# A change to a kernel

A Trainium2 kernel in raw Bass. Each change is traced through the code before it is run; then its result is given, and at the end why.

## The inputs

From the reference program:

~~~python
kernel_name = 'mk_macaron_d1_jaxref_r8_9a9d88'
~~~

The reference program's inputs, by name, type and shape:

~~~text
L0_attn_X: float32 [16, 256, 256]
L0_attn_Wq: float32 [256, 512]
L0_attn_Wk: float32 [256, 256]
L0_attn_Wv: float32 [256, 256]
L0_attn_Wo: float32 [512, 256]
L0_ffn_w_norm: float32 [256]
L0_ffn_w_router: float32 [256, 32]
L0_ffn_w_gate: float32 [32, 256, 176]
L0_ffn_w_up: float32 [32, 256, 176]
L0_ffn_w_down: float32 [32, 176, 256]
L0_ffn_sw_gate: float32 [256, 704]
L0_ffn_sw_up: float32 [256, 704]
L0_ffn_sw_down: float32 [704, 256]
L0_ffn_w_shared_gate: float32 [256, 1]
~~~

## The kernel

This version passes the check below. Parts that the changes do not touch are left out, as marked.

~~~python
from contextlib import ExitStack
import numpy as np
import concourse.bass as bass
from concourse import mybir
ACT = mybir.ActivationFunctionType
ALU = mybir.AluOpType
AX = mybir.AxisListType
F32 = mybir.dt.float32
F32R = mybir.dt.float32r
BF16 = mybir.dt.bfloat16
I32 = mybir.dt.int32
U32 = mybir.dt.uint32
NT = 32
NB = 8
D = 256
E = 32
F = 176
FS = 704
ROW = 264
TRASH = 4096
WEC = 1216
WSC = 1408
class Queue:
    def __init__(self, sem, tokens):
        self.sem, self.tokens, self.items, self.count, self.seen = sem, tokens, [], 0, {}
    def wait(self, keys):
        for key in keys:
            sem, value = self.tokens[key]
            if self.seen.get(sem, 0) < value:
                self.items.append((sem, value))
                self.seen[sem] = value
    def __call__(self, build, wait=(), done=None):
        self.wait(wait)
        if done is None:
            self.items.append((build, None, 0))
        else:
            self.count += 1
            self.tokens[done] = (self.sem, self.count)
            self.items.append((build, self.sem, 1))
    def dma(self, build, wait, done, slot):
        self.wait(wait)
        slot[1] += 16
        self.tokens[done] = (slot[0], slot[1])
        self.items.append((build, slot[0], 16))
    def emit(self, engine):
        for item in self.items:
            if len(item) == 2:
                engine.wait_ge(*item)
            else:
                build, sem, step = item
# ... lines 51 to 71 stand in the diff
    sem = lambda name: top.enter_context(nc.semaphore(name))
    PE, DVE, ACTQ, POOL, SP = (Queue(sem("done_" + n), T) for n in ("pe", "dve", "act", "pool", "sp"))
    def slot(name):
# ... lines 75 to 82 stand in the diff
    NF = 2
    rows_d = [dram(f"rows{f}", [TRASH + 128, ROW]) for f in range(NF)]
    acc_d = [[dram(f"acc{f}_{i}", [TRASH + 128, D]) for i in range(2)] for f in range(NF)]
    ht_d = [dram(f"ht{f}", [NB, 128, 2 * 512]) for f in range(NF)]
    sh_d = [dram(f"sh{f}", [4096, D]) for f in range(NF)]
    x2_d = dram("x2", [4096, D])
# ... lines 89 to 95 stand in the diff
    tri = sb("tri", [128, 128], BF16)
    ones = sb("ones", [128, 128], BF16)
    cols = sb("cols", [128, 2])
    wnb = sb("wnb", [128, D])
    wrt = sb("wrt", [128, 2, 64])
    zero = sb("zero", [128, ROW])
    wsh = sb("wsh", [128, 2, WSC], F32R)
    wsl = sb("wsl", [128, 2, WSC], F32R)
    wdh = sb("wdh", [128, 6, D], F32R)
    wdl = sb("wdl", [128, 6, D], F32R)
    sg = sb("sg", [128, NT])
    hf = [sb(f"hf{i}", [128, 2, 512]) for i in range(1)]
# ... lines 108 to 119 stand in the diff
    st = sb("st", [128, 4, 6])
    mv = sb("mv", [128, 4, 2])
    a8 = sb("a8", [128, 2, 4])
    y8 = sb("y8", [128, 2, 4])
# ... lines 124 to 136 left out
    pk = sb("pk", [128, 4, 4])
    am = sb("am", [128, 16, 128], BF16)
    ohx = sb("ohx", [128, 2, 4, 4, 32], BF16)
    lst = sb("lst", [128, 2, 32])
# ... lines 141 to 146 stand in the diff
    gr = [sb(f"gr{i}", [128, ROW]) for i in range(3)]
    gh = [sb(f"gh{i}", [128, 256], F32R) for i in range(2)]
    gl = [sb(f"gl{i}", [128, 256], F32R) for i in range(2)]
    w4 = [sb(f"w4{i}", [128, 4]) for i in range(2)]
    w1 = [sb(f"w1{i}", [128, 1]) for i in range(4)]
    ea = [sb(f"ea{i}", [128, F]) for i in range(2)]
# ... lines 153 to 201 stand in the diff
    load("wsd", stage[:, 2 * WSC:], wsd, "wsd")
    for n, (dst, src) in enumerate([(ident, ident_d), (stagec[0], iota_d), (iotae, iotae_d), (stagec[1], tri_d),
                                    (cols, cols_d)]):
        load("const", dst[:, :], src, "const")
# ... lines 206 to 208 left out
    ACTQ(lambda e: e.activation(wsh[:, :, :].rearrange("p c n -> p (c n)"), stage[:, 0:2 * WSC], ACT.Copy),
         ["ws"], "wsh")
    ACTQ(lambda e: e.activation(wdh[:, :, :].rearrange("p c n -> p (c n)"), stage[:, 2 * WSC:], ACT.Copy),
         ["wsd"], "wdh")
    DVE(lambda e: e.tensor_tensor(wsl[:, :, :].rearrange("p c n -> p (c n)"), stage[:, 0:2 * WSC],
# ... lines 214 to 218 left out
    DVE(lambda e: e.tensor_copy(tri[:, :], stagec[1][:, :]), [], "tri")
    DVE.wait(["tri"])
    PE.wait(["const", "wsl", "wdl", "tri"])
    POOL.wait(["const", "tri"])
    SP.wait(["tri", "zero"])
    def zero_rows(key, dst, n, cols_):
        src = zero[:, 0:cols_].unsqueeze(1).to_broadcast([128, n, cols_])
        SP.dma(lambda e: e.dma_start(dst.rearrange("(t p) d -> p t d", p=128), src), [], key, slot("z_" + key))
    def pre(f, b, src):
        i = b % 2
        X_, W_, H_, S_ = xt[i], rw[i], htf[i], sc[i]
# ... lines 230 to 236 stand in the diff
            SP.dma(lambda e: e.dma_start(X_[:, :, :], src["x"][512 * b:512 * b + 512, :].rearrange(
                "(j p) d -> p j d", p=128)), wait, k("x"), slot(f"x{i}"))
        @step(1)
        def _():
# ... lines 241 to 245 left out
            DVE(lambda e: e.tensor_scalar(a8[:, 1, :], mv[:, :, 1], 1.0 + 1e-6, 1e-11, op0=ALU.mult, op1=ALU.add),
# ... lines 247 to 259 left out
        def _():
# ... lines 261 to 279 left out
        def _():
# ... lines 281 to 289 left out
        def _():
# ... lines 291 to 306 left out
        def _():
# ... lines 308 to 323 left out
        def _():
# ... lines 325 to 354 left out
        def _():
# ... lines 356 to 378 left out
        def _():
# ... lines 380 to 388 left out
            else:
                DVE(lambda e: e.tensor_tensor(lst[:, :, :].rearrange("p a n -> p (a n)"), bank[:, 7, 0:64],
                                              lst[:, :, :].rearrange("p a n -> p (a n)"), op=ALU.add),
                    [k("lst"), ("list", f, b - 1)], k("list"))
            R["bank", 7] = [k("list")]
        return steps
    def indices(f):
        def fn():
            k = lambda name: (name, f)
            DVE(lambda e: e.tensor_scalar(ixa[:, :], lst[:, 0, :], 0.0, cols[:, 1:2], op0=ALU.is_equal, op1=ALU.mult),
                [("list", f, NB - 1)], k("ixa"))
            DVE(lambda e: e.scalar_tensor_tensor(ixb[:, :], lst[:, 1, :], 128.0, lst[:, 0, :], op0=ALU.mult,
                                                 op1=ALU.add), [], k("ixb"))
# ... lines 402 to 410 stand in the diff
                   [("ht", f, b)] + free(("hf", 0)), ("hf", f, b), slot("hf0"))
        def split(b):
            i = b % 2
            for c in range(2):
                ACTQ(lambda e, c=c: e.activation(hh[i][:, c, :], hf[0][:, c, :], ACT.Copy),
                     [("hf", f, b)] + free(("hh", i)), ("hh", f, b, c))
                DVE(lambda e, c=c: e.tensor_tensor(hl[i][:, c, :], hf[0][:, c, :], hh[i][:, c, :], op=ALU.subtract),
# ... lines 418 to 430 left out
        def up(b, p):
            def fn():
                i, s3 = p % 2, (6 * b + p) % 3
                k = lambda name: (name, f, b, p)
                S_, H3, L3 = sa[i], ah[s3], al[s3]
                ng = products(b, p, 256 * p, "gate")
                if p < 5:
                    ACTQ(lambda e: e.activation(S_[:, :], bank[:, ng, :], ACT.Silu), [k("gate")] + free(("sa", i)),
                         k("silu"))
                    R["bank", ng] = [k("silu")]
                    nu = products(b, p, 256 * p + 128, "up")
                    DVE(lambda e: e.tensor_tensor(S_[:, :], S_[:, :], bank[:, nu, :], op=ALU.mult),
                        [k("up"), k("silu")], k("a"))
                    R["bank", nu] = [k("a")]
                    ACTQ(lambda e: e.activation(H3[:, :], S_[:, :], ACT.Copy), [k("a")] + free(("ah", s3)), k("ah"))
                    DVE(lambda e: e.tensor_tensor(L3[:, :], S_[:, :], H3[:, :], op=ALU.subtract),
                        [k("ah")] + free(("ah", s3)), k("al"))
                else:
                    ACTQ(lambda e: e.activation(S_[0:64, :], bank[0:64, ng, :], ACT.Silu),
                         [k("gate")] + free(("sa", i)), k("silu"))
                    DVE(lambda e: e.tensor_tensor(S_[0:64, :], S_[0:64, :], bank[64:128, ng, :], op=ALU.mult),
                        [k("silu")], k("a"))
                    R["bank", ng] = [k("a")]
                    ACTQ(lambda e: e.activation(H3[0:64, :], S_[0:64, :], ACT.Copy), [k("a")] + free(("ah", s3)),
                         k("ah"))
                    DVE(lambda e: e.tensor_tensor(H3[64:128, :], S_[0:64, :], H3[0:64, :], op=ALU.subtract),
                        [k("ah")] + free(("ah", s3)), k("al"))
                R["sa", i] = [k("al"), k("ah")]
                if p == 5:
                    R["hh", b % 2] = [k("gate")]
            return fn
        def down(b, p):
            def fn():
                s3 = (6 * b + p) % 3
                H3, L3 = ah[s3], al[s3]
                for j in range(4):
                    o = bank[:, 3 + j // 2, 256 * (j % 2):256 * (j % 2) + 256]
                    tok = slice(128 * j, 128 * j + 128)
                    if p < 5:
                        terms = [(H3[:, tok], wdh[:, p, :]), (H3[:, tok], wdl[:, p, :]), (L3[:, tok], wdh[:, p, :])]
                    else:
                        terms = [(H3[:, tok], wdh[:, 5, :]), (H3[0:64, tok], wdl[0:64, 5, :])]
# ... lines 473 to 495 left out
        def finish(b, j, t, o):
# ... lines 497 to 502 left out
            DVE(lambda e: e.scalar_tensor_tensor(so[j][:, :], o, sg[:, t:t + 1], av[i][:, 0, :], op0=ALU.mult,
                                                 op1=ALU.add), [("down", f, b, 5, j | 1), ("avs", f, t), ("sg", f, b)]
                + free(("so", j)), ("so", f, t))
            R["av", i] = [("so", f, t)]
            SP.dma(lambda e: e.dma_start(sink[128 * t:128 * t + 128, :], so[j][:, :]), [("so", f, t)],
                   ("out", f, t), slot(f"so{j}"))
            R["so", j] = [("out", f, t)]
        def prep(b):
            def fn():
                fetch(b)
                split(b)
            return fn
# ... lines 515 to 530 stand in the diff
            def fn(e):
                i, (lo, hi) = e % 2, PART[n]
                SP.dma(lambda q: q.dma_start(wf[i][:, lo:hi], we[e][:, lo:hi]), free(("wf", i, n)), ("wf", f, e, n),
                       slot(f"wf{i}_{n}"))
# ... lines 535 to 541 stand in the diff
        def split_w(n):
            def fn(e):
                i, (lo, hi) = e % 2, PART[n]
                ACTQ(lambda q: q.activation(wh[i][:, lo:hi], wf[i][:, lo:hi], ACT.Copy),
                     [("wf", f, e, n)] + free(("wh", i, n)), ("wh", f, e, n))
                DVE(lambda q: q.tensor_tensor(wl[i][:, lo:hi], wf[i][:, lo:hi], wh[i][:, lo:hi], op=ALU.subtract),
                    [("wh", f, e, n)] + free(("wh", i, n)), ("wl", f, e, n))
                R["wf", i, n] = [("wl", f, e, n)]
            return fn
        def rows_T(e):
# ... lines 552 to 567 left out
        def gate_up(e):
# ... lines 569 to 578 left out
            ACTQ(lambda q: q.activation(ea[i][:, :], bank[:, GU, 0:F], ACT.Silu), [k("gu")] + free(("ea", i)),
                 k("es"))
            DVE(lambda q: q.tensor_tensor(ea[i][:, :], ea[i][:, :], bank[:, GU, F:2 * F], op=ALU.mult),
                [k("es")], k("ea"))
            R["bank", GU] = [k("ea")]
            R["wh", i, 0] = [k("gu")]
# ... lines 585 to 602 stand in the diff
            terms = []
            for a, w in ((eh, wh), (eh, wl), (el, wh)):
                terms.append((a[i][:, 0:128], w[i][:, 704:960]))
                terms.append((a[i][0:48, 128:256], w[i][0:48, 960:1216]))
            for m, (a, w) in enumerate(terms):
                PE(lambda q, a=a, w=w, m=m: q.matmul(bank[:, YB, 0:256], a, w, start=(m == 0), stop=(m == 5)),
                   [k("el"), ("wl", f, e, 1)] + (free(("bank", YB)) if m == 0 else []), k("y") if m == 5 else None)
            R["eh", i] = [k("y")]
            R["wh", i, 1] = [k("y")]
            ACTQ(lambda q: q.activation(ye[y][:, :], bank[:, YB, 0:256], ACT.Copy, scale=w1[y][:, :]),
                 [k("y"), k("w1")] + free(("ye", y)), k("ye"))
            R["bank", YB] = [k("ye")]
            R["w1", y] = [k("ye")]
            wait = [k("ye")]
            if e >= 2:
                wait.append(("add", f, e - 2))
            else:
                wait += [("acc", f, b) for b in range(NB)] + ["z_acc%d_0" % f, "z_acc%d_1" % f]
            POOL.dma(lambda q: q.indirect_dma_start(acc_d[f][e % 2], bass.IndirectOffsetOnAxis(ap=idx[:, e:e + 1],
                                                                                               axis=0),
                                                    ye[y][:, :], None, compute_op=ALU.add), wait, k("add"),
                     slot(f"add{e % 2}"))
            R["ye", y] = [k("add")]
# ... lines 626 to 640 stand in the diff
            SP.dma(lambda e, a=a: e.dma_start(av[i][:, a, :], acc_d[f][a][128 * t:128 * t + 128, :]),
                   [("adds", f), ("adds0", f)] + free(("av", i)), ("av", f, t, a), slot(f"av{i}_{a}"))
        SP.dma(lambda e: e.dma_start(so[j][:, :], sh_d[f][128 * t:128 * t + 128, :]),
               [("sh", f, t)] + free(("so", j)), ("shl", f, t), slot(f"so{j}"))
        POOL(lambda e: e.tensor_tensor(av[i][:, 0, :], av[i][:, 0, :], av[i][:, 1, :], op=ALU.add),
             [("av", f, t, 0), ("av", f, t, 1)], ("avs", f, t))
        DVE(lambda e: e.tensor_tensor(so[j][:, :], so[j][:, :], av[i][:, 0, :], op=ALU.add),
            [("avs", f, t), ("shl", f, t)], ("sum", f, t))
        R["av", i] = [("sum", f, t)]
# ... lines 650 to 689 stand in the diff
                "(j p) d -> p j d", p=128)), [("sh", 0, t) if partial(n) else ("out", 0, t) for t in (2 * n, 2 * n + 1)]
                + free(("xa", i)), ("xa", n), slot(f"xa{i}"))
            if partial(n):
                for a in range(2):
                    SP.dma(lambda e, a=a: e.dma_start(ax[a][:, :, :], acc_d[0][a][256 * n:256 * n + 256, :].rearrange(
                        "(j p) d -> p j d", p=128)), [("adds", 0), ("adds0", 0)] + free(("ax", a)), ("ax", n, a),
                        slot(f"ax{a}"))
        def norm(n):
            i = n % 4
            k = lambda name: (name, n)
            X_ = xa[i]
# ... lines 701 to 729 left out
        def hT(n):
# ... lines 731 to 742 left out
        PASS = [(0, 0), (1, 0), (0, 1)]
        def value(n):
# ... lines 745 to 753 left out
            ACTQ(lambda e: e.activation(vv[i][:, :, :], bank[:, 5, :].rearrange("p (t n) -> p t n", t=2), ACT.Copy),
                 [k("vp")] + free(("vv", i)), k("v"))
            R["bank", 5] = [k("v")]
        def unit(n, u, bk):
            k = lambda name: (name, n, u)
            w, x = (wqh, wql), (hth, htl)
            for h in range(2):
                for m, (a, b, c) in enumerate([(a, b, c) for a, b in PASS for c in range(2)]):
                    PE(lambda e, h=h, m=m, a=a, b=b, c=c: e.matmul(
# ... lines 763 to 769 stand in the diff
                                          op=ALU.mult), [k("qp"), "cs"] + free(("t1", i)), k("t1"))
            DVE(lambda e: e.scalar_tensor_tensor(t2[:, 0, :], P_[:, 1, :], -1.0, sin, op0=ALU.mult, op1=ALU.mult),
                free("t2"), k("t2a"))
            DVE(lambda e: e.tensor_tensor(t2[:, 1, :], P_[:, 0, :], sin, op=ALU.mult), free("t2"), k("t2"))
            R["bank", bk] = [k("t2")]
            POOL(lambda e: e.tensor_tensor(t1[i][:, :, :], t1[i][:, :, :], t2[:, :, :], op=ALU.add), [k("t2")],
                 k("rot"))
            R["t2"] = [k("rot")]
            Q_ = qhl[i]
            DVE(lambda e: e.tensor_copy(Q_[:, 0, :, :], t1[i][:, :, :]), [k("rot")] + free(("qhl", i)), k("qh"))
# ... lines 780 to 788 stand in the diff
            if u == 2:
                i, name, parts = n % 2, "ks", ((0, 32, 0, 32), (32, 96, 0, 64))
                dst = ks[i]
            else:
                i, name, parts = u, "qs", ((0, 64, 0, 64), (64, 96, 0, 32))
                dst = qs[i]
            for lo, hi, a, b in parts:
                SP.dma(lambda e, lo=lo, hi=hi, a=a, b=b: e.dma_start(
                    dst[lo:hi, :, :].rearrange("p h n -> p (h n)").bitcast(F32), src[a:b, :]),
                    [("qk", n, u)] + free((name, i)), ("stk", n, u), slot(f"{name}{i}"))
            R["qk", n % 2, u] = [("stk", n, u)]
        def scores(n, m):
            k = lambda name: (name, n, m)
            g, K_, Q_, P_ = m // 2, ks[n % 2], qs[m // 2], pp[(4 * n + m) % 2]
# ... lines 803 to 822 left out
            for b in range(3):
# ... lines 824 to 827 left out
                POOL(lambda e, v_=v_, pat=pat: e.affine_select(out=v_, in_=v_, pattern=pat, compare_op=ALU.is_ge,
                                                               fill=0.0, base=0, channel_multiplier=-1),
                     [k("exp")], k("p"))
        def pv(n, m):
            k = lambda name: (name, n, m)
            g, V_, P_ = m // 2, vv[n % 2], pp[(4 * n + m) % 2]
            for part in range(2):
                for what in ("y", "s"):
                    for v in range(2):
                        kv = 2 * m + v
                        j = kv % 4
                        if what == "y":
                            q, bk, l = 32 * j, 3, V_[:, part, 32 * kv:32 * kv + 32]
                        else:
                            q, bk, l = 32 * ((j + 2) % 4), 4, onec[:, g, :]
                        if part == 0:
                            o, r_ = bank[q:q + 32, bk, :], P_[:, 2 * v, :]
# ... lines 845 to 848 left out
                        else:
                            o = bank[q:q + 32, bk, :].rearrange("p (r n) -> p r n", r=2)[:, :, 128:256]
                            r_ = P_[:, 1, 256 * v:256 * v + 256].rearrange("p (r n) -> p r n", r=2)
                            first = False
                        PE(lambda e, o=o, l=l, r_=r_, first=first, part=part, what=what: e.matmul(
                            o, l, r_, start=first, stop=(part == 1), skip_group_check=True),
# ... lines 855 to 888 stand in the diff
        def scale_y(n, g):
            k = lambda name: (name, n, g)
# ... lines 891 to 957 stand in the diff
        for n, (s, v) in enumerate(DS.values()):
            T["lastd", n] = (s, v)
# ... lines 960 to 992 stand in the diff
            PE.emit(e)
        @block.vector
        def _(e):
            DVE.emit(e)
        @block.scalar
        def _(e):
            ACTQ.emit(e)
        @block.gpsimd
        def _(e):
            POOL.emit(e)
        @block.sync
        def _(e):
            SP.emit(e)
            for s, value in DS.values():
                e.wait_ge(s, value)
    top.close()
def layouts(inputs):
# ... lines 1010 to 1033 left out
    wqkv = np.concatenate([u.transpose(0, 2, 1).reshape(D, 256) for u in units] + [g["L0_attn_Wv"]], 1)
    wqkv = wqkv.reshape(2, 128, 1024).transpose(1, 0, 2).reshape(128, -1)
    wo = g["L0_attn_Wo"].reshape(2, 4, 2, 32, D).transpose(1, 3, 0, 2, 4).reshape(128, 4 * D)
    p = np.arange(128)
    tri = (p[:, None] < p[None, :]).astype(f32)
# ... lines 1039 to 1053 left out
def kernel(**inputs):
# ... lines 1055 to 1058 left out
    for name, a in layouts(inputs).items():
        a = np.ascontiguousarray(a)
        arrays[f"in_{name}_dram"] = a
        args.append(nc.dram_tensor(f"in_{name}_dram", a.shape, mybir.dt.from_np(a.dtype), kind="ExternalInput").ap())
# ... lines 1063 to 1066 left out
~~~

## The check

Each version is built for the chip and then run in the instruction-level simulator with its race detector on. The run must end, and the outputs must be finite and agree with the reference within bounds. A version can fail by a data race, a semaphore race, a deadlock, NaN or inf, wrong values, a read of memory that it has not written, or a refusal by the build. The simulator fills memory that was never written with NaN and refuses most reads of bytes that still belong to an earlier tile. The race detector takes semaphore waits and drains, with what follows from them, as order. Queue order serves between TensorE's matmuls and transposes, except in the row-tile case below; on another engine it does not order a compute instruction's write after an earlier compute instruction's read, whatever the distance. It also counts as data races, when nothing orders them, two engines on one PSUM bank and 32-partition quadrant, reads included; two matmuls from different row tiles of one tiling mode into one bank and quadrant; and two Pool instructions in which different Q7 cores both read or both write the same 16 partitions, the cores being counted from each operand's start partition. A wait on an engine's compute instruction covers its earlier compute instructions. Most reads of SBUF or PSUM bytes last written under another tensor's name are refused, padding included.

## Change 1, to the kernel above

~~~diff
--- before.py
+++ after.py
@@ -51,21 +51,20 @@
                 ins = build(engine)
                 if sem is not None:
                     ins.then_inc(sem, step)
-def merge(*lists):
-    tagged = []
-    for n, steps in enumerate(lists):
-        total = sum(w for w, _ in steps) or 1.0
-        at = 0.0
-        for w, fn in steps:
-            tagged.append(((at + 0.5 * w) / total, n, len(tagged), w, fn))
-            at += w
-    tagged.sort(key=lambda s: s[:3])
-    return [(w, fn) for _, _, _, w, fn in tagged]
-def run(steps):
-    for _, fn in steps:
-        fn()
+def schedule(timed, filler):
+    timed = sorted(((due, n, cost, fn) for n, (due, cost, fn) in enumerate(timed)), key=lambda x: x[:2])
+    now, order, f = 0.0, [], 0
+    for due, _, cost, fn in timed:
+        while now < due and f < len(filler) and filler[f][0] < due:
+            start, c, g = filler[f]
+            now = max(now, start) + c
+            order.append(g)
+            f += 1
+        now = max(now, due if cost else now) + cost
+        order.append(fn)
+    return order + [g for _, _, g in filler[f:]]
 def macaron_kernel(nc, X, ws, wsd, we, wr, wnorm, wqkv, wo, ident_d, iota_d, iotae_d, tri_d, cols_d,
-                   sel_d, cs_d, out):
+                   sel_d, cs_d, out, only=None, F0=4.0, PP=12.5, E0=140.0, EP=3.8, A0=270.0, AP_=17.2, QW=200.0):
     T, R, DS = {}, {}, {}
     top = ExitStack()
     bank = top.enter_context(nc.psum_tensor("banks", [128, 8, 512], F32))
@@ -75,8 +74,6 @@
         if name not in DS:
             DS[name] = [sem("dma_" + name), 0]
         return DS[name]
-    def alloc(ctx):
-        return lambda name, shape, dt=F32: ctx.enter_context(nc.sbuf_tensor(name, shape, dt))
     def free(res):
         return R.get(res, [])
     dram = lambda name, shape: nc.dram_tensor("d_" + name, shape, F32, kind="Internal").ap()
@@ -89,7 +86,15 @@
     qk_d = [[dram(f"qk{i}_{u}", [2 * 32 * 8 * 256]) for u in range(3)] for i in range(2)]
     sm_d = [dram(f"sm{i}", [2, 4, 512]) for i in range(2)]
     rc_d = [dram(f"rc{i}", [2, 4096]) for i in range(2)]
-    sb = alloc(top)
+    class Region:
+        def __init__(self, base):
+            self.base = self.at = base
+        def __call__(self, name, shape, dt=F32):
+            size = int(np.prod(shape[1:])) * (2 if dt == BF16 else 4)
+            t = nc.alloc_sbuf_tensor_at(name, shape, dt, offset=self.at)
+            self.at += (size + 31) // 32 * 32
+            return t
+    sb = Region((nc.sbuf_base + 31) // 32 * 32)
     ident = sb("ident", [128, 128])
     iota = sb("iota", [128, 128], BF16)
     iotae = sb("iotae", [128, 32])
@@ -108,12 +113,12 @@
     hh = [sb(f"hh{i}", [128, 2, 512], F32R) for i in range(2)]
     hl = [sb(f"hl{i}", [128, 2, 512], F32R) for i in range(2)]
     sa = [sb(f"sa{i}", [128, 512]) for i in range(2)]
+    so = [sb(f"so{i}", [128, D]) for i in range(4)]
+    av = [sb(f"av{i}", [128, 2, D]) for i in range(2)]
+    base_b = sb.at
     ah = [sb(f"ah{i}", [128, 512], F32R) for i in range(3)]
     al = [sb(f"al{i}", [128, 512], F32R) for i in range(3)]
-    so = [sb(f"so{i}", [128, D]) for i in range(4)]
-    av = [sb(f"av{i}", [128, 2, D]) for i in range(2)]
-    fctx = ExitStack()
-    sb = alloc(fctx)
+    base_c = sb.at
     xt = [sb(f"xt{i}", [128, 4, D]) for i in range(2)]
     rw = [sb(f"rw{i}", [128, 4, ROW]) for i in range(2)]
     htf = [sb(f"htf{i}", [128, 2, 512]) for i in range(2)]
@@ -141,6 +146,8 @@
     ixa = sb("ixa", [128, 32])
     ixb = sb("ixb", [128, 32])
     idx = sb("idx", [128, 32], U32)
+    base_d = max(sb.at, base_c + 36864)
+    sb = Region(base_d)
     wf = [sb(f"wf{i}", [128, WEC]) for i in range(2)]
     wh = [sb(f"wh{i}", [128, WEC], F32R) for i in range(2)]
     wl = [sb(f"wl{i}", [128, WEC], F32R) for i in range(2)]
@@ -153,49 +160,53 @@
     eh = [sb(f"eh{i}", [128, 256], F32R) for i in range(2)]
     el = [sb(f"el{i}", [128, 256], F32R) for i in range(2)]
     ye = [sb(f"ye{i}", [128, D]) for i in range(4)]
-    fctx.close()
-    wctx = ExitStack()
-    stage = alloc(wctx)("stage", [128, 2 * WSC + 6 * D])
-    stagec = [alloc(wctx)(f"stagec{i}", [128, 128]) for i in range(2)]
-    wctx.close()
-    actx = ExitStack()
-    sb = alloc(actx)
+    base_e = max(sb.at, base_d + 45056)
+    sb = Region(base_b)
+    yu = [[sb(f"yu{i}_{g}", [128, 512]) for g in range(2)] for i in range(2)]
+    sm = sb("sm", [128, 512])
+    rcb = sb("rcb", [16, 512], F32R)
+    assert sb.at <= base_c
+    sb = Region(base_c)
     wqh = sb("wqh", [128, 2, 1024], F32R)
     wql = sb("wql", [128, 2, 1024], F32R)
+    qhl = [sb(f"qhl{i}", [128, 2, 2, 256], F32R) for i in range(2)]
+    t1 = [sb(f"t1{i}", [128, 2, 256]) for i in range(2)]
+    t2 = sb("t2", [128, 2, 256])
+    hn = sb("hn", [128, 2, D])
+    hth = sb("hth", [128, 2, 256], F32R)
+    htl = sb("htl", [128, 2, 256], F32R)
+    assert sb.at <= base_d
+    sb = Region(base_d)
+    ks = [sb(f"ks{i}", [96, 8, 256], F32R) for i in range(2)]
+    qs = [sb(f"qs{i}", [96, 8, 256], F32R) for i in range(2)]
+    xa = [sb(f"xa{i}", [128, 2, D]) for i in range(4)]
+    ax = [sb(f"ax{i}", [128, 2, D]) for i in range(2)]
+    assert sb.at <= base_e
+    sb = Region(base_e)
     woh = sb("woh", [128, 4, D], F32R)
     wol = sb("wol", [128, 4, D], F32R)
-    with ExitStack() as wctx:
-        astage = alloc(wctx)("astage", [128, 3072])
-    ks = [sb(f"ks{i}", [96, 8, 256], F32R) for i in range(2)]
-    qs = [sb(f"qs{i}", [96, 8, 256], F32R) for i in range(2)]
     cs = sb("cs", [128, 2, 256])
     selw = sb("selw", [16, 2, 128])
     selr = sb("selr", [16, 2, 128], F32R)
     onec = sb("onec", [128, 2, 32])
-    xa = [sb(f"xa{i}", [128, 2, D]) for i in range(4)]
-    ax = [sb(f"ax{i}", [128, 2, D]) for i in range(2)]
-    hn = sb("hn", [128, 2, D])
-    hth = sb("hth", [128, 2, 256], F32R)
-    htl = sb("htl", [128, 2, 256], F32R)
+    base_g = sb.at
+    vv = [sb(f"vv{i}", [128, 2, 256]) for i in range(2)]
+    pp = [sb(f"pp{i}", [128, 3, 512]) for i in range(2)]
+    yh = [sb(f"yh{i}", [128, 512], F32R) for i in range(2)]
+    yl = [sb(f"yl{i}", [128, 512], F32R) for i in range(2)]
     ast = sb("ast", [128, 2, 6])
     amv = sb("amv", [128, 2, 2])
     a2 = sb("a2", [128, 2])
     y2 = sb("y2", [128, 2])
     t2_ = sb("t2_", [128, 2])
     nm2 = [sb(f"nm2{i}", [128, 2, 2]) for i in range(2)]
-    t1 = [sb(f"t1{i}", [128, 2, 256]) for i in range(2)]
-    t2 = sb("t2", [128, 2, 256])
-    qhl = [sb(f"qhl{i}", [128, 2, 2, 256], F32R) for i in range(2)]
-    vv = [sb(f"vv{i}", [128, 2, 256]) for i in range(2)]
-    pp = [sb(f"pp{i}", [128, 3, 512]) for i in range(2)]
-    yu = [sb(f"yu{i}", [128, 512]) for i in range(2)]
-    yh = [sb(f"yh{i}", [128, 512], F32R) for i in range(2)]
-    yl = [sb(f"yl{i}", [128, 512], F32R) for i in range(2)]
-    sm = sb("sm", [128, 512])
     rc = [sb(f"rc{i}", [128, 32]) for i in range(2)]
     rhl = [sb(f"rhl{i}", [128, 2, 32], F32R) for i in range(2)]
-    rcb = sb("rcb", [16, 512], F32R)
-    actx.close()
+    print("sbuf end", sb.at, nc.sbuf_usable_end)
+    sb = Region(base_g)
+    stage = sb("stage", [128, 2 * WSC + 6 * D])
+    stagec = [sb(f"stagec{i}", [128, 128]) for i in range(2)]
+    astage = Region(base_g)("astage", [128, 3072])
     def load(key, dst, src, name):
         SP.dma(lambda e: e.dma_start(dst, src), [], key, slot(name))
     load("ws", stage[:, 0:2 * WSC], ws, "ws")
@@ -230,7 +241,7 @@
         k = lambda name: (name, f, b)
         steps = []
         def step(w):
-            return lambda fn: steps.append((w, fn))
+            return steps.append
         @step(0.1)
         def _():
             wait = free(("xt", i)) + [(n, f, b) for n in src["ready"] if (n, f, b) in T]
@@ -402,9 +413,9 @@
             DVE(lambda e: e.scalar_tensor_tensor(idx[:, :], ixb[:, :], -1.0, ixa[:, :], op0=ALU.add, op1=ALU.add),
                 [k("ixb")] + free("idx"), k("idx"))
             R["lst"] = [k("idx")]
-        return [(0.1, fn)]
-    def shared(f, held, sink):
-        steps, lag = [], []
+        return fn
+    def shared(f, held, sink, ready):
+        steps = []
         seq = [0]
         def fetch(b):
             SP.dma(lambda e: e.dma_start(hf[0][:, :, :].rearrange("p c n -> p (c n)"), ht_d[f][b]),
@@ -515,16 +526,16 @@
         todo = [(b, p) for b in range(NB) for p in range(6)]
         for n, (b, p) in enumerate(todo):
             if b == 0 and p == 0:
-                steps.append((0.1, prep(0)))
-            steps.append((2.6 if p < 5 else 1.3, up(b, p)))
+                steps.append((ready(0), 0.0, prep(0)))
+            steps.append((ready(b), 2.6 if p < 5 else 1.3, up(b, p)))
             if p == 2 and b + 1 < NB:
-                steps.append((0.0, prep(b + 1)))
+                steps.append((ready(b + 1), 0.0, prep(b + 1)))
             if n >= 2:
-                steps.append((1.3, down(*todo[n - 2])))
-        steps.append((1.3, down(*todo[-2])))
-        steps.append((1.3, down(*todo[-1])))
+                steps.append((0.0, 1.3, down(*todo[n - 2])))
+        steps.append((0.0, 1.3, down(*todo[-2])))
+        steps.append((0.0, 1.3, down(*todo[-1])))
         return steps
-    def experts(f):
+    def experts(f, start, period):
         GU, TT, YB = 5, 6, 7
         PART = ((0, 704), (704, WEC))
         def fetch_w(n):
@@ -535,7 +546,7 @@
             return fn
         def fetch_g(e):
             g = e % 3
-            deps = [("rows", f, b) for b in range(NB)] + ["z_rows"] if e == 0 else []
+            deps = [("rows", f, b) for b in range(NB)] + ["z_rows%d" % f] if e == 0 else []
             POOL.dma(lambda q: q.indirect_dma_start(gr[g][:, :], None, rows_d[f],
                                                     bass.IndirectOffsetOnAxis(ap=idx[:, e:e + 1], axis=0)),
                      [("idx", f)] + deps + free(("gr", g)), ("gr", f, e), slot(f"gr{g}"))
@@ -585,18 +596,18 @@
         def act_T(e):
             i = e % 2
             k = lambda name: (name, f, e)
-            PE(lambda q: q.transpose(bank[:, TT, 256:384], ea[i][:, 0:128], ident[:, :]),
-               [k("ea")] + free(("bank", TT)), k("eT0"))
-            PE(lambda q: q.transpose(bank[0:48, TT, 384:512], ea[i][:, 128:176], ident[:, :]), [], k("eT"))
+            PE(lambda q: q.transpose(bank[:, YB, 256:384], ea[i][:, 0:128], ident[:, :]),
+               [k("ea")] + free(("bank", YB)), k("eT0"))
+            PE(lambda q: q.transpose(bank[0:48, YB, 384:512], ea[i][:, 128:176], ident[:, :]), [], k("eT"))
             R["ea", i] = [k("eT")]
-            ACTQ(lambda q: q.activation(eh[i][:, 0:128], bank[:, TT, 256:384], ACT.Copy), [k("eT")] + free(("eh", i)),
+            ACTQ(lambda q: q.activation(eh[i][:, 0:128], bank[:, YB, 256:384], ACT.Copy), [k("eT")] + free(("eh", i)),
                  k("eh0"))
-            ACTQ(lambda q: q.activation(eh[i][0:48, 128:256], bank[0:48, TT, 384:512], ACT.Copy), [], k("eh"))
-            DVE(lambda q: q.tensor_tensor(el[i][:, 0:128], bank[:, TT, 256:384], eh[i][:, 0:128], op=ALU.subtract),
+            ACTQ(lambda q: q.activation(eh[i][0:48, 128:256], bank[0:48, YB, 384:512], ACT.Copy), [], k("eh"))
+            DVE(lambda q: q.tensor_tensor(el[i][:, 0:128], bank[:, YB, 256:384], eh[i][:, 0:128], op=ALU.subtract),
                 [k("eh")] + free(("eh", i)), k("el0"))
-            DVE(lambda q: q.tensor_tensor(el[i][0:48, 128:256], bank[0:48, TT, 384:512], eh[i][0:48, 128:256],
+            DVE(lambda q: q.tensor_tensor(el[i][0:48, 128:256], bank[0:48, YB, 384:512], eh[i][0:48, 128:256],
                                           op=ALU.subtract), [k("eh")], k("el"))
-            R["bank", TT] = [k("el")]
+            R["bank", YB] = [k("el")]
         def down(e):
             i, y = e % 2, e % 4
             k = lambda name: (name, f, e)
@@ -626,15 +637,9 @@
             if e == E - 1:
                 T["adds", f] = T["add", f, e]
                 T["adds0", f] = T["add", f, e - 1]
-        stages = [(0, 0.0, fetch_w(0)), (1, 0.0, fetch_g), (2, 0.1, split_w(0)), (2, 0.0, fetch_w(1)),
-                  (3, 0.3, rows_T), (4, 0.9, gate_up), (4, 0.1, split_w(1)), (5, 0.3, act_T), (6, 0.7, down)]
-        steps = []
-        for s in range(E + 7):
-            for off, w, fn in reversed(stages):
-                e = s - off
-                if 0 <= e < E:
-                    steps.append((w, lambda fn=fn, e=e: fn(e)))
-        return steps
+        stages = [(-10.5, 0.0, fetch_w(0)), (-7.0, 0.0, fetch_w(1)), (-7.0, 0.0, fetch_g), (-4.0, 0.0, split_w(0)),
+                  (0.0, 0.0, split_w(1)), (0.0, 0.25, rows_T), (2.0, 0.9, gate_up), (4.8, 0.2, act_T), (6.8, 0.6, down)]
+        return [(start + period * e + off, cost, lambda fn=fn, e=e: fn(e)) for e in range(E) for off, cost, fn in stages]
     def combine(f, t, sink):
         i, j = t % 2, t % 4
         for a in range(2):
@@ -650,40 +655,34 @@
         SP.dma(lambda e: e.dma_start(sink[128 * t:128 * t + 128, :], so[j][:, :]), [("sum", f, t)],
                ("out", f, t), slot(f"so{j}"))
         R["so", j] = [("out", f, t)]
-    def ffn(f, src, held, sink, phase_a):
-        sh = shared(f, held, sink)
-        pres = [pre(f, b, src) for b in range(NB)]
-        order = []
-        for s in range(NB + 2):
-            plan = [(s - 2, (7,)), (s - 1, (3,)), (s, (0, 1)), (s - 1, (4,)), (s - 2, (8,)), (s, (2,)), (s - 1, (5, 6))]
-            for b, which in plan:
-                if 0 <= b < NB:
-                    order += [pres[b][x] for x in which]
-        at, cut = 0.0, []
-        total = sum(w for w, _ in sh)
-        bounds = [phase_a / NB * total, (NB - len(held)) / NB * total]
-        parts = [[], [], []]
-        for w, fn in sh:
-            at += w
-            parts[sum(at > x for x in bounds)].append((w, fn))
-        head, body = order[:9], order[9:]
-        return head + merge(body, parts[0]) + indices(f) + merge(experts(f), parts[1]), parts[2]
+    PRE_AT = [(-3.0, 0.0), (0.0, 0.0), (4.3, 0.0), (10.0, 0.9), (11.7, 0.6), (13.2, 0.2), (14.8, 0.0), (20.0, 0.1),
+              (25.0, 1.0)]
+    def ffn(f, src, t0, pre_period, exp_at, exp_period):
+        timed = []
+        for b in range(NB):
+            for (off, cost), fn in zip(PRE_AT, pre(f, b, src)):
+                timed.append((t0 + pre_period * b + off, cost, fn))
+        timed.append((t0 + pre_period * (NB - 1) + 26.5, 0.0, indices(f)))
+        return timed + experts(f, exp_at, exp_period)
     SCALE = 1.0 / (16.0 * 50.0)
-    def attention(partial):
+    def attention(partial, t0, period):
         def prepare():
-            SP.dma(lambda e: e.dma_start(astage[:, 0:2048], wqkv), [], "wqkv", slot("wqkv"))
+            SP.dma(lambda e: e.dma_start(astage[:, 0:2048], wqkv), ["wsl", "wdl", "tri"], "wqkv", slot("wqkv"))
             SP.dma(lambda e: e.dma_start(astage[:, 2048:3072], wo), [], "wo", slot("wo"))
             SP.dma(lambda e: e.dma_start(cs[:, :, :].rearrange("p c n -> p (c n)"), cs_d), [], "cs", slot("cs"))
             SP.dma(lambda e: e.dma_start(selw[:, :, :].rearrange("p c n -> p (c n)"), sel_d), [], "sel", slot("sel"))
-            for name, key, lo, hi, (h_, l_) in (("wqkv", "wq", 0, 2048, (wqh, wql)), ("wo", "wo2", 2048, 3072, (woh, wol))):
-                hv, lv = (x[:, :, :].rearrange("p c n -> p (c n)") for x in (h_, l_))
-                ACTQ(lambda e, hv=hv, lo=lo, hi=hi: e.activation(hv, astage[:, lo:hi], ACT.Copy), [name], key + "h")
-                DVE(lambda e, hv=hv, lv=lv, lo=lo, hi=hi: e.tensor_tensor(lv, astage[:, lo:hi], hv, op=ALU.subtract),
-                    [key + "h"], key + "l")
+            split_weights("wo", "wo2", 2048, 3072, woh, wol, [])
             DVE(lambda e: e.tensor_copy(selr[:, :, :], selw[:, :, :]), ["sel"], "selr")
             DVE(lambda e: e.memset(onec[:, :, :], 0.0), [], "onec0")
             for g in range(2):
                 DVE(lambda e, g=g: e.memset(onec[:, g, g:g + 1], 1.0), ["onec0"], "onec")
+        def prepare_q():
+            split_weights("wqkv", "wq", 0, 2048, wqh, wql, [("list", 0, NB - 1), ("rows", 0, NB - 1), ("acc", 0, NB - 1),
+                                                            ("rows", 0, NB - 2), ("acc", 0, NB - 2)])
+        def split_weights(name, key, lo, hi, h_, l_, wait):
+            hv, lv = (x[:, :, :].rearrange("p c n -> p (c n)") for x in (h_, l_))
+            ACTQ(lambda e: e.activation(hv, astage[:, lo:hi], ACT.Copy), [name] + wait, key + "h")
+            DVE(lambda e: e.tensor_tensor(lv, astage[:, lo:hi], hv, op=ALU.subtract), [key + "h"], key + "l")
         def fetch(n):
             i = n % 4
             SP.dma(lambda e: e.dma_start(xa[i][:, :, :], sh_d[0][256 * n:256 * n + 256, :].rearrange(
@@ -763,7 +762,7 @@
                         bank[:, bk, 256 * h:256 * h + 256], w[a][:, c, 256 * u + 128 * h:256 * u + 128 * h + 128],
                         x[b][:, c, :], start=(m == 0), stop=(m == 5)),
                        [("hl", n), "wql"] + free(("bank", bk)), k("qp"))
-            i = (3 * n + u) % 2
+            i = (3 * n + (u + 1) % 3) % 2
             P_ = bank[:, bk, :].rearrange("p (h n) -> p h n", h=2)
             cos, sin = cs[:, 0, :], cs[:, 1, :]
             DVE(lambda e: e.tensor_tensor(t1[i][:, :, :], P_, cos.unsqueeze(1).to_broadcast([128, 2, 256]),
@@ -780,9 +779,13 @@
             DVE(lambda e: e.tensor_tensor(Q_[:, 1, :, :], t1[i][:, :, :], Q_[:, 0, :, :], op=ALU.subtract),
                 [k("qh")], k("ql"))
             R["t1", i] = [k("ql")]
+        def unit_out(n, u):
+            k = lambda name: (name, n, u)
+            i = (3 * n + (u + 1) % 3) % 2
+            Q_ = qhl[i]
             dst = qk_d[n % 2][u].rearrange("(l h p n) -> p l h n", l=2, h=2, p=128)
             SP.dma(lambda e: e.dma_start(dst, Q_[:, :, :, :].bitcast(F32)), [k("ql")] + free(("qk", n % 2, u)),
-                   k("qk"), slot(f"qk{i}"))
+                   k("qk"), slot(f"qk{u}"))
             R["qhl", i] = [k("qk")]
         def stack(n, u):
             src = qk_d[n % 2][u].rearrange("(d n) -> d n", n=2048)
@@ -855,34 +858,39 @@
                            [k("p"), ("v", n), "onec"] + free(("bank", bk)), k(what))
             R["pp", (4 * n + m) % 2] = [k("s")]
             if m % 2:
-                ACTQ(lambda e: e.activation(yu[g][:, :], bank[:, 3, :], ACT.Copy), [k("y")] + free(("yu", g)),
+                ACTQ(lambda e: e.activation(yu[n % 2][g][:, :], bank[:, 3, :], ACT.Copy), [k("y")] + free(("yu", n % 2, g)),
                      ("yu", n, g))
                 R["bank", 3] = [("yu", n, g)]
             if m == 3:
                 R["vv", n % 2] = [k("y")]
                 ACTQ(lambda e: e.activation(sm[:, :], bank[:, 4, :], ACT.Copy), [k("s")] + free("sm"), ("sm", n))
                 R["bank", 4] = [("sm", n)]
-                i = n % 2
-                for g_ in range(2):
-                    src = sm[g_:128:32, :]
-                    SP.dma(lambda e, g_=g_, src=src: e.dma_start(sm_d[i][g_], src), [("sm", n)] + free(("smd", i)),
-                           ("smd", n), slot("smd"))
-                R["sm"] = [("smd", n)]
-        def recip(n):
+        def sums_out(n):
+            i = n % 2
+            for g in range(2):
+                src = sm[g:128:32, :]
+                SP.dma(lambda e, g=g, src=src: e.dma_start(sm_d[i][g], src), [("sm", n)] + free(("smd", i)),
+                       ("smd", n), slot("smd"))
+            R["sm"] = [("smd", n)]
+        def sums_in(n):
             i = n % 2
             SP.dma(lambda e: e.dma_start(rc[i][:, :], sm_d[i].rearrange("g j (a b) -> (g j a) b", b=32)),
                    [("smd", n)] + free(("rc", i)), ("rcl", n), slot(f"rcl{i}"))
             R["smd", i] = [("rcl", n)]
+        def recip(n):
+            i = n % 2
             DVE(lambda e: e.reciprocal(rc[i][:, :], rc[i][:, :]), [("rcl", n)], ("rc", n))
             DVE(lambda e: e.tensor_copy(rhl[i][:, 0, :], rc[i][:, :]), [("rc", n)] + free(("rhl", i)), ("rh", n))
             DVE(lambda e: e.tensor_tensor(rhl[i][:, 1, :], rc[i][:, :], rhl[i][:, 0, :], op=ALU.subtract),
                 [("rh", n)], ("rl", n))
             R["rc", i] = [("rl", n)]
-        def recip2(n):
+        def recip_out(n):
             i = n % 2
             SP.dma(lambda e: e.dma_start(rc_d[i].rearrange("l (p b) -> p l b", p=128), rhl[i][:, :, :].bitcast(F32)),
                    [("rl", n)] + free(("rcd", i)), ("rcd", n), slot(f"rcd{i}"))
             R["rhl", i] = [("rcd", n)]
+        def recip_in(n):
+            i = n % 2
             SP.dma(lambda e: e.dma_start(rcb[:, :].bitcast(F32), rc_d[i].rearrange("l (r q) -> (l r) q", q=512)),
                    [("rcd", n)] + free("rcb"), ("rcb", n), slot("rcb"))
             R["rcd", i] = [("rcb", n)]
@@ -891,67 +899,50 @@
             bk = 6
             PE(lambda e: e.matmul(bank[:, bk, :], selr[:, g, :], rcb[:, :], start=True, stop=True),
                [("rcb", n), "selr"] + free(("bank", bk)), k("bc"))
-            DVE(lambda e: e.tensor_tensor(yu[g][:, :], yu[g][:, :], bank[:, bk, :], op=ALU.mult),
+            DVE(lambda e: e.tensor_tensor(yu[n % 2][g][:, :], yu[n % 2][g][:, :], bank[:, bk, :], op=ALU.mult),
                 [k("bc"), k("yu")], k("yn"))
             R["bank", bk] = [k("yn")]
-            ACTQ(lambda e: e.activation(yh[g][:, :], yu[g][:, :], ACT.Copy), [k("yn")] + free(("yh", g)), k("yh"))
-            DVE(lambda e: e.tensor_tensor(yl[g][:, :], yu[g][:, :], yh[g][:, :], op=ALU.subtract),
+            ACTQ(lambda e: e.activation(yh[g][:, :], yu[n % 2][g][:, :], ACT.Copy), [k("yn")] + free(("yh", g)), k("yh"))
+            DVE(lambda e: e.tensor_tensor(yl[g][:, :], yu[n % 2][g][:, :], yh[g][:, :], op=ALU.subtract),
                 [k("yh")] + free(("yh", g)), k("yl"))
-            R["yu", g] = [k("yl")]
+            R["yu", n % 2, g] = [k("yl")]
             if g == 1:
                 R["rcb"] = [k("bc")]
-        def project(n):
-            k = lambda name: (name, n)
+        def project(n, t):
             y, w = (yh, yl), (woh, wol)
-            for t in range(2):
-                terms = [(a, b, g, r) for g in range(2) for a, b in PASS for r in range(2)]
-                for m, (a, b, g, r) in enumerate(terms):
-                    PE(lambda e, t=t, m=m, a=a, b=b, g=g, r=r: e.matmul(
-                        bank[:, 7, 256 * t:256 * t + 256], y[b][g][:, 256 * r + 128 * t:256 * r + 128 * t + 128],
-                        w[a][:, 2 * g + r, :], start=(m == 0), stop=(m == 11)),
-                       [("yl", n, g), "wo2l"] + free(("bank", 7)), ("o", n))
+            terms = [(a, b, g, r) for g in range(2) for a, b in PASS for r in range(2)]
+            for m, (a, b, g, r) in enumerate(terms):
+                PE(lambda e, m=m, a=a, b=b, g=g, r=r: e.matmul(
+                    bank[:, 7, 256 * t:256 * t + 256], y[b][g][:, 256 * r + 128 * t:256 * r + 128 * t + 128],
+                    w[a][:, 2 * g + r, :], start=(m == 0), stop=(m == 11)),
+                   [("yl", n, g), "wo2l"] + (free(("bank", 7)) if t == 0 else []), ("o", n))
+            if t == 0:
+                return
             for g in range(2):
                 R["yh", g] = [("o", n)]
             i = n % 4
             DVE(lambda e: e.tensor_tensor(xa[i][:, :, :], xa[i][:, :, :],
                                           bank[:, 7, :].rearrange("p (t n) -> p t n", t=2), op=ALU.add),
-                [("o", n)], ("x2", n))
+                [("o", n), ("hn", n)], ("x2", n))
             R["bank", 7] = [("x2", n)]
+        def out(n):
+            i = n % 4
             SP.dma(lambda e: e.dma_start(x2_d[256 * n:256 * n + 256, :].rearrange("(j p) d -> p j d", p=128),
-                                         xa[i][:, :, :]), [("x2", n), ("hn", n)], ("x2d", n), slot(f"x2{i}"))
+                                         xa[i][:, :, :]), [("x2", n)], ("x2d", n), slot(f"x2{i}"))
             R["xa", i] = [("x2d", n)]
-        B = 16
-        slots = []
-        for s in range(B + 5):
-            steps = []
-            def add(n, fn, *a):
-                if 0 <= n < B:
-                    steps.append((1.0, lambda: fn(n, *a)))
-            add(s - 3, scores, 0)
-            add(s - 1, norm)
-            add(s - 4, scale_y, 0)
-            add(s - 4, scale_y, 1)
-            add(s - 1, hT)
-            add(s - 3, scores, 1)
-            add(s - 3, pv, 0)
-            add(s - 1, unit, 2, 6)
-            add(s - 3, scores, 2)
-            add(s - 3, pv, 1)
-            add(s - 1, unit, 0, 5)
-            add(s - 3, scores, 3)
-            add(s - 3, pv, 2)
-            add(s - 1, unit, 1, 6)
-            add(s - 4, project)
-            add(s, fetch)
-            add(s - 3, pv, 3)
-            add(s - 1, value)
-            add(s - 1, stack, 2)
-            add(s - 3, recip)
-            add(s - 3, recip2)
-            add(s - 2, stack, 0)
-            add(s - 2, stack, 1)
-            slots.append(steps)
-        return prepare, slots
+        S0 = 24.0
+        plan = [(-4.5, 0, fetch), (0.0, 0, norm), (9.0, 0.45, hT), (10.5, 1.3, unit, 2, 6), (12.5, 1.3, unit, 0, 5),
+                (15.0, 1.3, unit, 1, 6), (17.0, 1.3, value), (15.5, 0, unit_out, 2), (18.0, 0, unit_out, 0),
+                (20.0, 0, unit_out, 1), (18.2, 0, stack, 2), (20.6, 0, stack, 0), (22.8, 0, stack, 1)]
+        plan += [(S0 + 4.3 * m, 0.65, scores, m) for m in range(4)]
+        plan += [(S0 + 6.3 + 4.3 * m, 1.45, pv, m) for m in range(4)]
+        P = S0 + 21.5
+        plan += [(P, 0, sums_out), (P + 2.5, 0, sums_in), (P + 4.8, 0, recip), (P + 5.7, 0, recip_out),
+                 (P + 8.0, 0, recip_in), (P + 10.3, 0.22, scale_y, 0), (P + 10.6, 0.22, scale_y, 1),
+                 (P + 13.5, 1.3, project, 0), (P + 15.0, 1.3, project, 1), (P + 17.5, 0, out)]
+        timed = [(t0 + period * n + off, cost, lambda fn=fn, n=n, a=a: fn(n, *a)) for n in range(16)
+                 for off, cost, fn, *a in plan]
+        return prepare, prepare_q, timed
     def settle(queues=(PE, DVE, ACTQ, POOL, SP)):
         for n, q in enumerate(queues):
             T["last", n] = (q.sem, q.count)
@@ -960,33 +951,27 @@
         keys = [("last", n) for n in range(5)] + [("lastd", n) for n in range(len(DS))]
         for q in queues:
             q.wait(keys)
-    zero_rows("z_rows", rows_d[0][TRASH:TRASH + 128, :], 1, ROW)
-    f = 0
-    for a in range(2):
-        lo = 0 if a else TRASH
-        zero_rows(f"z_acc{f}_{a}", acc_d[f][a][lo:, :], (TRASH + 128 - lo) // 128, D)
-    src = {"x": X, "ready": []}
-    steps, tail = ffn(0, src, {7}, sh_d[0], 4)
-    run(steps)
-    run(tail)
-    settle()
-    prepare, slots = attention(lambda n: n < 14)
+    HELD = {7}
+    for f in range(NF):
+        zero_rows(f"z_rows{f}", rows_d[f][TRASH:TRASH + 128, :], 1, ROW)
+        for a in range(2):
+            lo = 0 if a else TRASH
+            zero_rows(f"z_acc{f}_{a}", acc_d[f][a][lo:, :], (TRASH + 128 - lo) // 128, D)
+    prepare, prepare_q, att = attention(lambda n: n < 14, A0, AP_)
     prepare()
-    for sl in slots:
-        run(sl)
+    timed = ffn(0, {"x": X, "ready": []}, F0, PP, E0, EP) + [(QW, 0.0, prepare_q)] + att
+    fill = shared(0, HELD, sh_d[0], lambda b: F0 + PP * b + 17.0)
+    for fn in schedule(timed, fill):
+        fn()
     settle()
     R.clear()
-    src = {"x": x2_d, "ready": []}
-    zero_rows("z_rows1", rows_d[1][TRASH:TRASH + 128, :], 1, ROW)
-    for a in range(2):
-        lo = 0 if a else TRASH
-        zero_rows(f"z_acc1_{a}", acc_d[1][a][lo:, :], (TRASH + 128 - lo) // 128, D)
-    steps, tail = ffn(1, src, {7}, out, 4)
-    run(steps)
-    run(tail[:9])
+    timed = ffn(1, {"x": x2_d, "ready": []}, 0.0, PP, E0, EP)
+    fill = shared(1, HELD, out, lambda b: PP * b + 17.0)
+    order = schedule(timed, fill)
+    for fn in order:
+        fn()
     for t in range(28):
         combine(1, t, out)
-    run(tail[9:])
     with nc.Block() as block:
         @block.tensor
         def _(e):
~~~

### Trace

1. The diff, in order.
   - `merge`/`run` become `schedule(timed, filler)`. It sorts by `due` and slips filler into gaps.
   - `Region` places SBUF by offset. Attention buffers now alias FFN buffers: `yu`, `sm`, `rcb` on `ah`/`al`; `wqh`, `wql`, `qhl`, `t1`, `t2`, `hn`, `hth`, `htl` on `xt` onward; `ks`, `qs`, `xa`, `ax` on `wf` onward; `stage`/`astage` on `vv` onward.
   - `pre`, `indices`, `shared` and `experts` return dues. `act_T` moves from bank 6 to bank 7. `z_rows%d` is renamed.
   - `attention` gains `prepare_q` and a timed plan. `unit` loses its store to `unit_out`, and its slot index becomes `(3 * n + (u + 1) % 3) % 2`. The store semaphore becomes `qk{u}`.
   - `yu` is doubled. `recip` and the sum transfers are split, `project` is split by `t`, and `out` is separate.
   - The driver interleaves FFN 0 with attention.

2. `schedule`. Every token is looked up in `self.tokens` when a step is traced, so waits name only earlier-traced work. In-order queues built from one trace order give no cycle. A resource hazard left to `R`, however, is closed only if `R[...]` is set before the next `free(...)` is evaluated. So the order of dues decides correctness.

3. Region sizes. `ah`+`al` are 6 × 2048 = 12288 bytes. `yu` 8192 + `sm` 2048 + `rcb` 2048 = 12288, so the assert holds. From `base_c`: 16384 + `qhl` 8192 + `t1` 4096 + `t2` 2048 + `hn` 2048 + `hth`/`htl` 4096 = 36864, equal to the stated floor. From `base_d`: 16384 + 16384 + 8192 + 4096 = 45056, which fits. The whole total cannot be formed, since lines 124-136 are left out.

4. Does `fetch(0)` write `xa[0]` over live expert data? `xa[0]` is at `base_d` + 32768..34816. `gh` is at 32352..34400 and `gl` follows, last read by `gate_up(31)`, due 140 + 117.8 + 2 = 259.8. The DMA waits only on `("sh", 0, 0)`, `("sh", 0, 1)` and an empty `free`. Filler by hand: the gap ends at 33.5, with 169 of filler, 17.9 of pre cost and 62.4 of expert cost left, so, attention's own cost aside, filler ends near 282.8. At 259.8 the filler still to come begins near `up(7,1)`/`down(6,5)`. Thus shared `down(6,5)` falls after `gate_up(31)`. It also precedes `fetch(0)` at 265.5: `now` is 264.0 against due 264.6. Its evacuation follows PE, and the SP queue stores its tiles (the store lines are left out). That would put `gate_up(31)` before `xa[0]`. This is narrow but appears ordered.

5. The other aliases. `ax` waits on `("adds", 0)` and `("adds0", 0)`, so `el` and `ye` are finished. Later `xa` fetches stand behind those waits on SP. `norm(0)` uses `ax`, so `idx` is no longer needed when `hn` is written, whether or not they overlap. `prepare_q` waits on the list, rows and acc of blocks 6 and 7 before writing over `xt`/`rw`. `astage` waits on `wsl`, `wdl`, `tri`, which cover the `stage` readers. `yu` is first written after `pv(0,1)` near 304.6, past the filler. These close.

6. `experts` dues, period 3.8. Slot reuse for e against e-2 is 7.6 earlier: `split_w(0)` at -11.6 before `fetch_w(0)` at -10.5; `gate_up` at -5.6 before `split_w(0)` at -4; `down` at -0.8 before `split_w(1)` at 0. Bank 7: `down(e)` at 6.8 before `act_T(e+1)` at 8.6, and each sets `R["bank", YB]`. The `start=True` matmul clears bits over the whole bank, per the Trainium skill's PSUM page, but it waits for `el`, after both transposes have been read. Clean.

7. Attention slot reuse. `xa`: `out(n)` at 24 + 21.5 + 17.5 = 63.0; `fetch(n+4)` at 68.8 - 4.5 = 64.3. Fine. `hn`: `hT(n)` at 9, `norm(n+1)` at 17.2. Fine. `hth`: `value(n)` at 17, `hT(n+1)` at 26.2. Fine.

8. `qhl` with `unit` and `unit_out`. The dues are `(10.5, 1.3, unit, 2, 6)`, `(12.5, 1.3, unit, 0, 5)`, `(15.0, 1.3, unit, 1, 6)`, then `(15.5, 0, unit_out, 2)`, `(18.0, 0, unit_out, 0)`, `(20.0, 0, unit_out, 1)`. Slots for n = 0: u = 2 gives (0 + 0) % 2 = 0; u = 0 gives 1; u = 1 gives (0 + 2) % 2 = 0. Units 2 and 1 share `qhl[0]`. For n = 1: 3 % 2 = 1, 4 % 2 = 0, 5 % 2 = 1, so units 2 and 1 share `qhl[1]`. For n = 15: 45, 46, 47, the same pattern.

9. Is the store of unit 2 registered before unit 1 overwrites the slot? `R["qhl", i] = [k("qk")]` is set only in `unit_out`, at 15.5. Unit 1 evaluates `[k("rot")] + free(("qhl", i))` at 15.0. Sorting is by due, so 285.0 precedes 285.5 and nothing swaps them; cost changes `now`, never the order of timed items. At n = 0 `free` is empty. At n = 1 slot 1 holds the store of `(0, 0)`, not of `(1, 2)`.

10. Could another wait order them? `unit_out(n, 2)` reads `Q_[:, :, :, :]` after `("ql", n, 2)`, a lower bound only. The DVE `tensor_copy` of unit 1 needs `("rot", n, 1)`, which rests on `t2`, `qp`, `("hl", n)` and the bank 6 release; `t1[i]` needs `("ql", n, 2)`. None derives from semaphore `dma_qk2`. Its first waiter is `stack(n, 2)` at 18.2 on SP, after unit 1's instructions are on the DVE queue. So the DMA read of `qhl[i]` and unit 1's `qh` and `ql` writes are unordered. If the DMA is late, stack 2 would also receive unit 1's numbers.

11. Forecast. The space and the narrow `xa[0]` alias stay minor doubts. The `qhl` fault is in printed lines, recurs in all 16 blocks and is unordered on every schedule. The detector should report a data race between the SP DMA read of `qhl0` and the DVE write of unit 1 in the first block. Wrong values would come only second.

Verdict before the run: it fails with a data race (chance of passing: 4 in 100).

### Result

The version failed with a data race.

~~~text
RaceCondition: Single-core race (core 0)
WRITE(qhl0_150) without proper synchronization with prior op READ(qhl0_150) that updates dma_qk2 to 16, but this WRITE only waited on dma_qk2 >= 0. The prior op is SDMA packets on HWDGE queue of SP (qSPDynamicHW) engines 0,1,2,3,4,5,6,7,8,9,10,11,12,13,14,15 (#169 on engine 0).
Prior Instruction I-16131 :  SP DMACopy out=[dt.float32@d_qk0_2_set:[[256, 128], [32768, 4], [1, 256]]] in=[dt.float32@qhl0_150_set:[[1024, 128], [256, 4], [1, 256]]] queue=qSPDynamicHW mode=Copy oob_is_err=True cce_op=AluOpType.bypass single_packet=False ant_dge_precooked=True  update:S[dma_qk2]+=16
Current Instruction I-8755 : DVE TensorCopy wait:S[done_pool]>=107 out=[dt.float32r@qhl0_150_set:[[1024, 128], [1, 512]]] in=[dt.float32@t10_152_set:[[512, 128], [1, 512]]]  update:S[done_dve]++1
~~~

## Trying a fix

Step 9 found this fault, with the slots from step 8 and the missing order from step 10: the DMA to `d_qk0_2` reads `qhl0`, and unit 1's `tensor_copy` writes it with `dma_qk2 >= 0`. `unit_out(n, 2)` must be traced before `unit(n, 1)`.

~~~diff
--- before.py
+++ after.py
@@ -933,5 +933,5 @@
         S0 = 24.0
         plan = [(-4.5, 0, fetch), (0.0, 0, norm), (9.0, 0.45, hT), (10.5, 1.3, unit, 2, 6), (12.5, 1.3, unit, 0, 5),
-                (15.0, 1.3, unit, 1, 6), (17.0, 1.3, value), (15.5, 0, unit_out, 2), (18.0, 0, unit_out, 0),
+                (15.0, 1.3, unit, 1, 6), (17.0, 1.3, value), (14.5, 0, unit_out, 2), (18.0, 0, unit_out, 0),
                 (20.0, 0, unit_out, 1), (18.2, 0, stack, 2), (20.6, 0, stack, 0), (22.8, 0, stack, 1)]
         plan += [(S0 + 4.3 * m, 0.65, scores, m) for m in range(4)]
~~~

At 14.5 the store is traced after unit 2 at 10.5 and before unit 1 at 15.0, so `free(("qhl", i))` returns its token in all 16 blocks. Stores 0 and 1, at 18.0 and 20.0, precede their slots' next uses at 27.7 and 29.7. The new DVE wait makes no cycle, and no space changes. The remaining risk is a later fault in the aliases of the second FFN, which the first run never reached. Chance of passing: 77 in 100.

The patched version passed the check.

The pass bears out the cause, and no second fault shows; the patched version was not run on a chip. Moving one due cures the race: unit 1 now waits for the store that reads its slot. It gives up the overlap of unit 1's copy with that store, which was the fault. A due between 15.5 and 17.0 for `unit, 1` would order them too.

## Why change 1 failed

The rule comes from the code: `R` yields only what was traced earlier, so a release protects a slot only if its record is traced before the next `free` on that slot. In the passing kernel the store stood in `unit`, so the token was set before the next unit was traced. A chip could meet this fault: the Trainium skill's DMA page says only the full semaphore count shows a transfer finished, so a late DMA could store unit 1's values as unit 2's (not run).

The trace in hindsight. Steps 8 to 10 decided it, and step 11 named the very pair. One clause of step 1 is false: `pre` now returns bare functions (`return steps.append`) and `indices` returns `fn`, so only `shared` and `experts` return dues; `ffn` attaches the others from `PRE_AT` and the 26.5 offset. The verdict does not rest on it. Step 4 rested on the left-out `sh` store lines and on a hand estimate of the filler. The patched version keeps that `xa[0]` alias and its `fetch` due, so its pass settles step 4 for the simulator, along with the untotalled SBUF space of step 3, since the repair changes no allocation.

To carry over. When a buffer's store and its release record move out of the producer into a separately timed step, compare that step's due with the due of the next producer on the same slot, for each slot parity.
